# A change to a kernel

A Trainium2 kernel in raw Bass. Each change is traced through the code before it is run; then its result is given, and at the end why.

## The inputs

From the reference program:

~~~python
kernel_name = 'mk_conv_preact_d2_conv_nchw384_r2_e15f68'
~~~

The reference program's inputs, by name, type and shape:

~~~text
x: float32 [16, 192, 32, 32]
L0_conv_in_proj_w: float32 [844, 192]
L0_conv_conv_w: float32 [448, 1, 3, 3]
L0_conv_conv_b: float32 [448]
L0_conv_dt_bias: float32 [12]
L0_conv_A_log: float32 [12]
L0_conv_D: float32 [12]
L0_conv_norm_w: float32 [384]
L0_conv_norm_b: float32 [384]
L0_conv_out_proj_w: float32 [192, 384]
L1_conv_W_proj: float32 [416, 192]
L1_conv_b_proj: float32 [416]
L1_conv_A_log: float32 [192, 16]
L1_conv_D: float32 [192]
L1_conv_dt_bias: float32 [192]
L1_conv_W_out: float32 [192, 192]
L1_conv_b_out: float32 [192]
~~~

## The kernel

This version passes the check below. Parts that the changes do not touch are left out, as marked.

~~~python
from contextlib import ExitStack
import concourse.bass as bass
from concourse import mybir
ALU = mybir.AluOpType
ACT = mybir.ActivationFunctionType
F32 = mybir.dt.float32
BF16 = mybir.dt.bfloat16
AX_X = mybir.AxisListType.X
P = 128
B, C, H, W = 16, 192, 32, 32
L = H * W
Q = 128
NCH = L // Q
CB_ = C - P
GROUP = 6
NG = C // GROUP
GEPS = 1e-5
LEPS = 1e-5
DI = 384
NS = 32
NH = 12
HD = 32
XM = DI // P
CONVD = DI + 2 * NS
PROJ0 = 2 * DI + 2 * NS + NH
ZD = DI + NH
HPB = 4
NRB = NH // HPB
MASKED = -1e30
S1 = 16
PROJ1 = 2 * C + 2 * S1
DG = P // S1
NDG = C // DG
HALF = L // 2
CPH = HALF // Q
UNITS = 2 * NDG
SLOTS = UNITS
FILLS = 9
FILL_AT = (4, 4, 5, 5, 6, 6, 7, 8, 9)
CONV_AT = 6
TAPS = (6, 6, 6, 6, 6, 6, 5, 5, 4, 3, 3, 3, 4)
CONV_GROUPS = ((0, 0), (1, 0), (3, 0), (2, 0), (0, 1), (1, 1), (2, 1))
SSD_AT = 14
SSD_LAST = 9
PRE_AT = SSD_AT + 2 * (NCH - 1) + SSD_LAST
P1_AT = (4, 4, 5, 5, 6, 7)
END_AT = (37, 10)
COL_DB, COL_D, COL_B, COL_C = C, 2 * P, 2 * C, 2 * C + P
WCOLS = 2 * C + 2 * P
PIECE = (0, 2)
MID = 1
P1_TILES = (("dA", 0), ("xdB", 0), ("xdB", 1), ("xA", 0), ("B", 0), ("C", 0), ("dA", 1), ("xA", 1), ("B", 1), ("C", 1))
EARLY = 6
RING = 4
HRING = 3
CRING = 3
MID_STORE_AT = 8
YQ = 2
YG = NDG // YQ
class Signal:
    def __init__(self, sem, per_image):
        self.sem, self.per_image = sem, per_image
    def at(self, n, k):
        return n * self.per_image + k
class Steps:
    def __init__(self, eng, raised, n):
        self.eng, self.raised, self.n, self.done = eng, raised, n, 0
    def __call__(self, ins):
        self.done += 1
        ins.then_inc(self.raised.sem, 1)
        self.eng.wait_ge(self.raised.sem, self.raised.at(self.n, self.done))
def build(nc, scratch, x_d, inw_d, cw_d, cb_d, dtb_d, alog0_d, d0_d, nw_d, nb_d, outw_d,
          wp_d, bp_d, alog1_d, d1_d, dtb1_d, wo_d, bo_d, out_d):
    with ExitStack() as ctx:
        def sb(name, shape, dt=F32):
            return ctx.enter_context(nc.sbuf_tensor(name, shape, dt))
        def sem(name):
            return ctx.enter_context(nc.semaphore(name))
        def sig(name, per_image):
            return Signal(sem(name), per_image)
        bank = [ctx.enter_context(nc.psum_tensor(f"bank{i}", [P, 512], F32)) for i in range(8)]
        B_GATE, B_OUT, B_YSUM = 0, 1, 2
        B_XY, B_CBT, B_STATE = 3, 4, 5
        B_YT, B_LAST = (6, 0), (7, 1)
        FILL_BANKS = (3, 4, 5)
        B_CSUM = 3
        ROW_BANKS = (6, 6, 7)
# ... lines 88 to 161 left out
        xcm = [sb(f"xcm{p}", [P, 3, HALF]) for p in range(2)]
        brep = [sb(f"brep{p}", [P, L]) for p in range(2)]
        crep = [sb(f"crep{p}", [P, L]) for p in range(2)]
        delta = sb("delta", [P, 3, HALF])
        u1 = sb("u1", [P, 3, HALF])
        drep = sb("drep", [P, RING, HALF])
# ... lines 168 to 227 left out
        z_ps = sig("z_ps", NCH)
        gated = sig("gated", NCH)
        o0_ps = sig("o0_ps", NCH)
        x1_ready = sig("x1_ready", 2 * NCH)
        p1_ps = sig("p1_ps", 10)
        p1_copied = sig("p1_copied", 10)
        spe_ready = sig("spe_ready", 2)
        spl_ready = sig("spl_ready", 2)
        delta_ready = sig("delta_ready", 2)
        u1_first = sig("u1_first", 1)
        u1_second = sig("u1_second", 1)
        kept_first = sig("kept_first", 16 * 6)
        kept_second = sig("kept_second", 16 * 2)
        delta_read = [sig(f"delta_read{k}", 16 * UNITS // RING) for k in range(RING)]
        u_read = [sig(f"u_read{k}", 16 * UNITS // RING) for k in range(RING)]
        w_made = sig("w_made", UNITS)
        decay_ready = sig("decay_ready", UNITS)
        scanned = sig("scanned", UNITS)
# ... lines 246 to 260 left out
        def bc(ap, shape):
            return ap.to_broadcast(shape)
        def chunk_at(s, stage):
            c, odd = divmod(s - SSD_AT - stage, 2)
            return c if not odd and 0 <= c < NCH else -1
        def passes(eng, run):
            run(-1, 1, False, False, True)
            run(0, 0, True, False, True)
            with eng.Fori(0, (B - 2) // 2) as i:
                run(2 * i + 1, 1, True, True, True)
                run(2 * i + 2, 0, True, True, True)
            run(B - 1, 1, True, True, False)
            run(B, 0, False, True, False)
# ... lines 274 to 311 left out
        def _(sp):
            n = [0]
            def load(dst, src):
                sp.dma_start(dst, src, allow_slow_non_contiguous=True).then_inc(s_wload, 16)
                n[0] += 1
            def load_x(k):
                sp.dma_start(xa[:, :], x_d[k, 0:P, :]).then_inc(x_loaded.sem, 16)
                sp.dma_start(xb[:, :], x_d[k, P:C, :]).then_inc(x_loaded.sem, 16)
# ... lines 320 to 342 left out
            for h in range(2):
                load(d1c[h * CB_:(h + 1) * CB_, 1:2], d1_d[P:C].rearrange("(p a) -> p a", a=1))
            sp.wait_ge(s_const, 1)
            load(boc[:, 0:1], bo_d[0:P].rearrange("(p a) -> p a", a=1))
            load(boc[0:CB_, 1:2], bo_d[P:C].rearrange("(p a) -> p a", a=1))
# ... lines 348 to 353 left out
            assert n[0] == NLOADS, n
            def keep(par, which, src, piece, done):
                if piece == MID:
                    for h in range(2):
                        sp.dma_start(scratch[par, which, P:C, h * HALF:(h + 1) * HALF],
                                     src[h * CB_:(h + 1) * CB_, MID, :]).then_inc(done.sem, 16)
                else:
                    h = piece // 2
                    sp.dma_start(scratch[par, which, 0:P, h * HALF:(h + 1) * HALF], src[:, piece, :]).then_inc(done.sem, 16)
            def read_repeated(b, i, par, prev):
                hf, g = i // NDG, i % NDG
                if i == 0:
                    sp.wait_ge(kept_first.sem, kept_first.at(b, 16 * 6))
                elif i >= RING or prev:
                    sp.wait_ge(scanned.sem, scanned.at(b, i - RING + 1))
                for which, (dst, read) in enumerate(((drep, delta_read), (urep, u_read))):
                    if which == 1 and i == NDG - 1:
                        sp.wait_ge(kept_second.sem, kept_second.at(b, 16 * 2))
                    src = scratch[par, which, g * DG:(g + 1) * DG, hf * HALF:(hf + 1) * HALF]
                    sp.dma_start(dst[:, i % RING, :], bc(src.unsqueeze(0), [S1, DG, HALF])).then_inc(read[i % RING].sem, 16)
            def traffic(b, par, scan, end, first, load_next):
                for s in range(SLOTS):
                    if end and s == END_AT[1] + CPH + RING + 1:
                        sp.wait_ge(out_ready.sem, out_ready.at(b - 1, NCH))
                        sp.dma_start(out_d[b - 1, 0:P, :], x1a[1 - par][:, :]).then_inc(stored.sem, 16)
                        sp.dma_start(out_d[b - 1, P:C, :], x1b[1 - par][:, :]).then_inc(stored.sem, 16)
                    if scan:
                        if s == MID_STORE_AT:
                            sp.wait_ge(delta_ready.sem, delta_ready.at(b, 2))
                            keep(par, 0, delta, 2, kept_second)
                            sp.wait_ge(u1_second.sem, u1_second.at(b, 1))
                            keep(par, 1, u1, 2, kept_second)
                        read_repeated(b, s, par, end)
                    if load_next and s == PRE_AT + RING:
                        sp.wait_ge(x1_ready.sem, x1_ready.at(b + 1, 2 * NCH))
                        load_x(b + 2)
                if first:
                    sp.wait_ge(delta_ready.sem, delta_ready.at(b + 1, 1))
                    for piece in (0, MID):
                        keep(1 - par, 0, delta, piece, kept_first)
                    sp.wait_ge(u1_first.sem, u1_first.at(b + 1, 1))
                    for piece in (0, MID):
                        keep(1 - par, 1, u1, piece, kept_first)
            traffic(-1, 1, False, False, True, True)
            traffic(0, 0, True, False, True, True)
            with sp.Fori(0, (B - 4) // 2) as i:
                traffic(2 * i + 1, 1, True, True, True, True)
                traffic(2 * i + 2, 0, True, True, True, True)
            traffic(B - 3, 1, True, True, True, True)
            traffic(B - 2, 0, True, True, True, False)
            traffic(B - 1, 1, True, True, False, False)
            traffic(B, 0, False, True, False, False)
            sp.wait_ge(stored.sem, B * 32)
        @block.gpsimd
        def _(pool):
            done = [0]
            def made_before(ins):
                done[0] += 1
                ins.then_inc(s_pool, 1)
                pool.wait_ge(s_pool, done[0])
            made_before(nc.gpsimd.memset(wt1b[CB_:CB_ + 2, :], 0.0))
            nc.gpsimd.memset(boc[:, :], 0.0).then_inc(s_const, 1)
            pool.wait_ge(s_const, 1)
            made_before(nc.gpsimd.memset(xnb[CB_:CB_ + 2, :], 1.0))
            for t in (ident, identb, maskneg):
# ... lines 419 to 442 left out
            def group_rstd(n, g):
                pool.wait_ge(gve_ready.sem, gve_ready.at(n, g + 1))
                nc.gpsimd.tensor_tensor(gr[:, :], gv[:, :], neghalf[:, :], ALU.pow).then_inc(grstd_ready.sem, 1)
            def scaled_x(n, c):
                pool.wait_ge(xt_copied.sem, xt_copied.at(n, c + 1))
                if c == 0:
                    pool.wait_ge(wend_ready.sem, wend_ready.at(n, 1))
                if c >= 2:
                    pool.wait_ge(state_ps.sem, state_ps.at(n, c - 1))
                nc.gpsimd.tensor_tensor(xw[:, c % 2, :].rearrange("p (h d) -> p h d", d=HD),
                                        xtok[:, c % 2, 0:DI].rearrange("p (h d) -> p h d", d=HD),
                                        bc(wend[:, c, :].unsqueeze(2), [P, NH, HD]), ALU.mult).then_inc(xw_ready.sem, 1)
            def attention(n, c, h0, h1):
                pool.wait_ge(row_exp.sem, row_exp.at(n, NRB * c + h1 // HPB))
                pool.wait_ge(cbt_copied.sem, cbt_copied.at(n, c + 1))
                a = att[:, c % 2, h0:h1, :]
                nc.gpsimd.tensor_tensor(a, a, bc(cbt[:, c % 2, :].unsqueeze(1), [P, h1 - h0, Q]),
                                        ALU.mult).then_inc(att_ready.sem, 1)
            def layer_rstd(n, c):
                pool.wait_ge(lve_ready.sem, lve_ready.at(n, c + 1))
                nc.gpsimd.tensor_tensor(lrs[:, c % 2:c % 2 + 1], lve[:, c % 2:c % 2 + 1], neghalf[:, 0:1],
                                        ALU.pow).then_inc(lrs_ready.sem, 1)
            def first_block(n, s):
                if s == 3:
                    group_rstd(n, 0)
                c = chunk_at(s, 1)
                if c >= 0:
                    if c < NCH - 1:
                        scaled_x(n, c)
                    attention(n, c, 0, HPB)
                c = chunk_at(s, 2)
                if c >= 0:
                    attention(n, c, HPB, NH)
                c = chunk_at(s, 4)
                if c >= 0:
                    layer_rstd(n, c)
                if s == PRE_AT + 3:
                    group_rstd(n, 1)
            def second_half(n, s, par):
                if s == 4:
                    pool.wait_ge(delta_ready.sem, delta_ready.at(n, 2))
                    nc.gpsimd.tensor_tensor(u1[:, 2, :], delta[:, 2, :], xcm[par][:, 2, :], ALU.mult).then_inc(u1_second.sem, 1)
            def states_by_c(n, i, par, prev):
                hf = i // NDG
                pool.wait_ge(scanned.sem, scanned.at(n, i + 1))
                if i == 0:
                    pool.wait_ge(p1_copied.sem, p1_copied.at(n, EARLY))
                if i == NDG:
                    pool.wait_ge(p1_copied.sem, p1_copied.at(n, 10))
                if i >= CRING or prev:
                    pool.wait_ge(y_sum_ps.sem, y_sum_ps.at(n, i - CRING + 1))
                nc.gpsimd.tensor_tensor(hc[:, i % CRING, :], hst[:, i % HRING, :], crep[par][:, hf * HALF:(hf + 1) * HALF],
                                        ALU.mult).then_inc(hc_ready.sem, 1)
            def run(b, par, scan, end, first):
                for s in range(SLOTS if scan or first else 2):
                    if s < 2:
# ... lines 499 to 508 left out
        def _(act):
# ... lines 510 to 518 left out
            for s0, d in ((0, COL_B), (S1, COL_C)):
                nc.scalar.copy(wt1b[CB_:CB_ + 1, d:d + P].rearrange("p (n d) -> p n d", d=DG),
                               bc(bbc[CB_:CB_ + 1, s0:s0 + S1].unsqueeze(2), [1, S1, DG])).then_inc(s_wev, 1)
            nc.scalar.activation(aneg0[:, :], aneg0[:, :], ACT.Exp).then_inc(s_wev, 1)
            nc.scalar.activation(aneg1[:, :], aneg1[:, :], ACT.Exp).then_inc(s_wev, 1)
# ... lines 524 to 550 left out
            def first_block(n, s, step, par, last, again):
                for k, at in enumerate(FILL_AT):
                    if s == at + 1:
                        copy_fill(n, k)
                if s == 10:
                    act.wait_ge(dtx_ready.sem, dtx_ready.at(n, 1))
                    step(nc.scalar.activation(dte[:, :, :], dtx[:, :, :], ACT.Abs))
                    nc.scalar.activation(dte[:, :, :], dte[:, :, :], ACT.Exp, scale=-1.0).then_inc(dte_ready.sem, 1)
                    act.wait_ge(dte_ready.sem, dte_ready.at(n, 1))
                    nc.scalar.activation(dtl[:, :, :], dte[:, :, :], ACT.Ln, bias=1.0).then_inc(dtl_ready.sem, 1)
                if s == 12:
                    act.wait_ge(csum_ready.sem, csum_ready.at(n, 1))
                    nc.scalar.activation(lndt[:, :, :], lndt[:, :, :], ACT.Ln).then_inc(lndt_ready.sem, 1)
                    nc.scalar.activation(cexp[:, :, :, :], csum[:, :, :, :], ACT.Exp).then_inc(cexp_ready.sem, 1)
                    nc.scalar.activation(wend[:, :, :], wend[:, :, :], ACT.Exp).then_inc(wexp_ready.sem, 1)
                c = chunk_at(s, 6)
                if c >= 0:
                    act.wait_ge(yt_ps.sem, yt_ps.at(n, c + 1))
                    if c >= 2:
                        act.wait_ge(o0_ps.sem, o0_ps.at(n, c - 1))
                    for m in range(XM):
                        ins = nc.scalar.activation(yzt[:, c % 2, m, :], bank[B_CBT][:, (m + 1) * Q:(m + 2) * Q],
                                                   ACT.Identity, bias=nbc[:, m:m + 1], scale=nwc[:, m:m + 1])
                    ins.then_inc(yt_made.sem, 1)
                c = chunk_at(s, 2)
                if c >= 0:
                    exp_rows(n, c, 1)
                    exp_rows(n, c, 2)
                c = chunk_at(s, 1)
                if c >= 0:
                    exp_rows(n, c, 0)
                    act.wait_ge(xt_ps.sem, xt_ps.at(n, c + 1))
                    if c >= 2:
                        act.wait_ge(xw_ready.sem, xw_ready.at(n, c - 1))
                        act.wait_ge(state_ps.sem, state_ps.at(n, c - 1))
                    nc.scalar.copy(xtok[:, c % 2, :], bank[B_XY][:, 0:DI + NS]).then_inc(xt_copied.sem, 1)
                    act.wait_ge(cb_ps.sem, cb_ps.at(n, c + 1))
                    if c >= 2:
                        act.wait_ge(att_ready.sem, att_ready.at(n, 2 * (c - 1)))
                    nc.scalar.copy(cbt[:, c % 2, :], bank[B_CBT][:, 0:Q]).then_inc(cbt_copied.sem, 1)
                for k in range(EARLY):
                    if s == PRE_AT + P1_AT[k] + 1:
                        copy_projected(n, k, par, last, again)
                if s == PRE_AT + 6:
                    softplus_parts(n, 0, step)
            def silu(n, s):
                if s in SILU_AT:
                    half = SILU_AT.index(s)
                    act.wait_ge(conv_done.sem, conv_done.at(n, (4, 7)[half]))
                    for m in range(XM):
                        v = xs[m][:, half * HALF:(half + 1) * HALF]
                        nc.scalar.activation(v, v, ACT.Silu, bias=cb[:, m:m + 1]).then_inc(silu_done.sem, 1)
                    if half == 0:
                        for h in range(2):
                            for k, dst in enumerate((bs, cs_)):
                                r = 64 * h + NS * k
                                nc.scalar.activation(dst[:, h * HALF:(h + 1) * HALF], bcacc[r:r + NS, :], ACT.Silu,
                                                     bias=cb[r:r + NS, XM:XM + 1]).then_inc(silu_done.sem, 1)
                    nc.scalar.preload_act_table_set(EXP_LN)
            def copy_projected(n, k, par, last, again):
                act.wait_ge(p1_ps.sem, p1_ps.at(n, k + 1))
                if k == 0 and last:
                    act.wait_ge(kept_second.sem, kept_second.at(n - 1, 16 * 2))
                if k == 0 and again:
                    act.wait_ge(y1t_copied.sem, y1t_copied.at(n - 2, NCH))
                    act.wait_ge(hc_ready.sem, hc_ready.at(n - 2, UNITS))
                what, h = P1_TILES[k]
                ps = bank[P1_BANKS[k]]
                if what == "xdB":
                    rows_h = slice(h * CB_, (h + 1) * CB_)
                    nc.scalar.copy(xcm[par][rows_h, MID, :], ps[0:CB_, :])
                    nc.scalar.copy(delta[rows_h, MID, :], ps[CB_:P, :]).then_inc(p1_copied.sem, 1)
                else:
                    dst = {"dA": delta[:, PIECE[h], :], "xA": xcm[par][:, PIECE[h], :],
                           "B": brep[par][:, h * HALF:(h + 1) * HALF], "C": crep[par][:, h * HALF:(h + 1) * HALF]}[what]
                    nc.scalar.copy(dst, ps[:, :]).then_inc(p1_copied.sem, 1)
            def softplus_parts(n, h, step):
                cc = slice(0, 2) if h == 0 else slice(2, 3)
                act.wait_ge(p1_copied.sem, p1_copied.at(n, 3 if h == 0 else EARLY + 1))
                act.wait_ge(y_ps.sem, y_ps.at(n, NCH))
                step(nc.scalar.activation(sp_e[:, cc, :], delta[:, cc, :], ACT.Abs))
                nc.scalar.activation(sp_e[:, cc, :], sp_e[:, cc, :], ACT.Exp, scale=-1.0).then_inc(spe_ready.sem, 1)
                act.wait_ge(spe_ready.sem, spe_ready.at(n, h + 1))
                nc.scalar.activation(sp_l[:, cc, :], sp_e[:, cc, :], ACT.Ln, bias=1.0).then_inc(spl_ready.sem, 1)
            def second_half(n, s, par, step):
                for k in (EARLY, EARLY + 1):
                    if s == 1:
                        copy_projected(n, k, par, False, False)
                if s == 1:
                    softplus_parts(n, 1, step)
                for k in (EARLY + 2, EARLY + 3):
                    if s == 2 + k - EARLY - 2:
                        copy_projected(n, k, par, False, False)
            def copy_y(n, q, prev):
                hf, k = q // YQ, q % YQ
                act.wait_ge(y_sum_ps.sem, y_sum_ps.at(n, YG * (q + 1)))
                if q == 0 and prev:
                    act.wait_ge(y1t_ps.sem, y1t_ps.at(n - 1, NCH))
                nc.scalar.copy(y1[:, CPH * hf:CPH * (hf + 1), k * YG * DG:(k + 1) * YG * DG],
                               bank[B_YSUM][:, 0:CPH * YG * DG].rearrange("p (c d) -> p c d", d=YG * DG)).then_inc(y1_copied.sem, 1)
            def finish(n, s, h, par):
                j = s - END_AT[h]
# ... lines 653 to 660 left out
                if 1 <= j <= CPH:
# ... lines 662 to 665 left out
                    nc.scalar.activation(x1b[par][:, t], bank[B_LAST[h]][0:CB_, Q:2 * Q], ACT.Identity,
                                         bias=boc[0:CB_, 1:2]).then_inc(out_ready.sem, 1)
            def run(b, par, scan, end, first):
                step = Steps(act, act_steps, b + 1)
                mid_step = Steps(act, act_mid_steps, b)
                for s in range(SLOTS if scan or first else END_AT[1] + CPH + 1):
                    if scan:
                        read = delta_read[s % RING]
                        act.wait_ge(read.sem, read.at(b, 16 * (s // RING + 1)))
                        if s >= 2 or end:
                            act.wait_ge(scanned.sem, scanned.at(b, s - 1))
                        g = s % NDG
                        nc.scalar.activation(decay[:, s % 2, :], drep[:, s % RING, :], ACT.Exp,
# ... lines 679 to 701 left out
        def _(dve):
# ... lines 703 to 713 left out
            def channel_stats(t, k, n, h):
                return nc.vector.bn_stats(st[0:n, k, h, :], t[:, h * HALF:(h + 1) * HALF])
            def channel_moments():
                nc.vector.memset(spare[:, :], 0.0)
                nc.vector.bn_aggr(mv[:, 0, :], st[:, 0, :, :].rearrange("p a s -> p (a s)")).then_inc(stats_ready.sem, 1)
                nc.vector.bn_aggr(mv[0:CB_, 1, :], st[0:CB_, 1, :, :].rearrange("p a s -> p (a s)")).then_inc(stats_ready.sem, 1)
            def group_deviation(n, g, step):
                dve.wait_ge(gmean_ps.sem, gmean_ps.at(n, g + 1))
                step(nc.vector.tensor_scalar(gm[:, :], bank[3][:, 0:2], 1.0 / GROUP, None, ALU.mult))
                step(nc.vector.tensor_tensor(gd[:, :], mv[:, :, 0], gm[:, :], ALU.subtract))
                step(nc.vector.tensor_tensor(gd[:, :], gd[:, :], gd[:, :], ALU.mult))
                nc.vector.tensor_tensor(gq[:, :], gd[:, :], mv[:, :, 1], ALU.add).then_inc(gdev_ready.sem, 1)
            def group_variance(n, g):
                dve.wait_ge(gvar_ps.sem, gvar_ps.at(n, g + 1))
                nc.vector.tensor_scalar(gv[:, :], bank[4][:, 0:2], 1.0 / GROUP, GEPS, ALU.mult, ALU.add).then_inc(gve_ready.sem, 1)
            def normalise_groups(n, g, ta, tb):
                dve.wait_ge(grstd_ready.sem, grstd_ready.at(n, g + 1))
                nc.vector.tensor_scalar(xna[:, :], ta, gm[:, 0:1], gr[:, 0:1], ALU.subtract, ALU.mult).then_inc(xn_ready.sem, 1)
                nc.vector.tensor_scalar(xnb[0:CB_, :], tb, gm[0:CB_, 1:2], gr[0:CB_, 1:2],
                                        ALU.subtract, ALU.mult).then_inc(xn_ready.sem, 1)
# ... lines 734 to 750 left out
            def softplus(v, e, l, u, out, step):
                step(nc.vector.tensor_scalar(u, e, 1.0, None, ALU.add))
                step(nc.vector.scalar_tensor_tensor(u, u, -1.0, e, ALU.add, ALU.subtract))
                step(nc.vector.tensor_tensor(u, l, u, ALU.subtract))
                return nc.vector.scalar_tensor_tensor(out, v, 0.0, u, ALU.max, ALU.add)
            def carry_state(n, c, step):
                sv = state[:, :].rearrange("p (h d) -> p h d", d=HD)
                dve.wait_ge(state_ps.sem, state_ps.at(n, c + 1))
                if c == 0:
                    nc.vector.tensor_copy(state[:, :], bank[B_STATE][0:NS, 0:DI]).then_inc(state_ready.sem, 1)
                    return
                step(nc.vector.tensor_tensor(sv, sv, bc(cexp[0:NS, 1, c, :].unsqueeze(2), [NS, NH, HD]), ALU.mult))
                nc.vector.tensor_tensor(state[:, :], state[:, :], bank[B_STATE][0:NS, 0:DI], ALU.add).then_inc(state_ready.sem, 1)
            def from_state(n, c):
                dve.wait_ge(inter_ps.sem, inter_ps.at(n, c))
                nc.vector.tensor_tensor(yint[:, c % 2, :].rearrange("p (h d) -> p h d", d=HD),
                                        bank[B_STATE][:, 0:DI].rearrange("p (h d) -> p h d", d=HD),
                                        bc(cexp[:, 0, c, :].unsqueeze(2), [P, NH, HD]), ALU.mult).then_inc(yint_ready.sem, 1)
# ... lines 769 to 783 left out
            def normalise(n, c):
                dve.wait_ge(lrs_ready.sem, lrs_ready.at(n, c + 1))
                nc.vector.tensor_scalar(y0[:, c % 2, :], y0[:, c % 2, :], lmv[:, c % 2, 0:1], lrs[:, c % 2:c % 2 + 1],
                                        ALU.subtract, ALU.mult).then_inc(ynorm_ready.sem, 1)
            def gate(n, c):
                dve.wait_ge(yt_made.sem, yt_made.at(n, c + 1))
                dve.wait_ge(z_ps.sem, z_ps.at(n, c + 1))
                yz = yzt[:, c % 2, :, :].rearrange("p m q -> p (m q)")
                nc.vector.tensor_tensor(yz, yz, bank[B_GATE][:, 0:DI], ALU.mult).then_inc(gated.sem, 1)
            def residual(n, c, par):
                dve.wait_ge(o0_ps.sem, o0_ps.at(n, c + 1))
                t = slice(c * Q, (c + 1) * Q)
                nc.vector.tensor_tensor(x1a[par][:, t], bank[B_OUT][:, 0:Q], xa[:, t], ALU.add).then_inc(x1_ready.sem, 1)
                nc.vector.tensor_tensor(x1b[par][:, t], bank[B_OUT][0:CB_, Q:2 * Q], xb[:, t], ALU.add).then_inc(x1_ready.sem, 1)
# ... lines 798 to 852 left out
            def first_block_later(n, s, step, par, again):
                if s == 0:
                    dve.wait_ge(x_loaded.sem, x_loaded.at(n, 32))
                    for h in range(2):
                        channel_stats(xa, 0, P, h)
                        ins = channel_stats(xb, 1, CB_, h)
                    step(ins)
                    channel_moments()
                if 0 <= s - CONV_AT < len(TAPS):
                    for k in range(sum(TAPS[:s - CONV_AT]), sum(TAPS[:s - CONV_AT + 1])):
                        conv_tap(n, k, step)
                c = chunk_at(s, SSD_LAST)
                if c in (CPH - 1, NCH - 1):
                    h = c // CPH
                    dve.wait_ge(x1_ready.sem, x1_ready.at(n, 2 * (c + 1)))
                    channel_stats(x1a[par], 0, P, h)
                    ins = channel_stats(x1b[par], 1, CB_, h)
                    if h:
                        step(ins)
                        channel_moments()
                if s == PRE_AT + 7:
                    softplus_piece(n, 0, step)
                if s == PRE_AT + 8:
                    dve.wait_ge(delta_ready.sem, delta_ready.at(n, 1))
                    dve.wait_ge(p1_copied.sem, p1_copied.at(n, 4))
                    nc.vector.tensor_tensor(u1[:, 0:2, :], delta[:, 0:2, :], xcm[par][:, 0:2, :], ALU.mult).then_inc(u1_first.sem, 1)
            def softplus_piece(n, h, step):
                cc = slice(0, 2) if h == 0 else slice(2, 3)
                dve.wait_ge(spl_ready.sem, spl_ready.at(n, h + 1))
                d = delta[:, cc, :]
                softplus(d, sp_e[:, cc, :], sp_l[:, cc, :], u1[:, cc, :], d, step).then_inc(delta_ready.sem, 1)
            def inputs(b, i, par):
                hf = i // NDG
                if i == 0:
                    dve.wait_ge(p1_copied.sem, p1_copied.at(b, EARLY))
                if i == NDG:
                    dve.wait_ge(p1_copied.sem, p1_copied.at(b, 10))
                read = u_read[i % RING]
                dve.wait_ge(read.sem, read.at(b, 16 * (i // RING + 1)))
                w = urep[:, i % RING, :]
                nc.vector.tensor_tensor(w, w, brep[par][:, hf * HALF:(hf + 1) * HALF], ALU.mult).then_inc(w_made.sem, 1)
            def scan_unit(n, i, prev):
                hf, g = i // NDG, i % NDG
                dve.wait_ge(decay_ready.sem, decay_ready.at(n, i + 1))
                dve.wait_ge(w_made.sem, w_made.at(n, i + 1))
                if i >= HRING or prev:
                    dve.wait_ge(hc_ready.sem, hc_ready.at(n, i - HRING + 1))
                    if HRING <= i < NDG + HRING:
                        dve.wait_ge(carried.sem, carried.at(n, i - HRING + 1))
                if hf:
                    dve.wait_ge(carried.sem, carried.at(n, g + 1))
                nc.vector.tensor_tensor_scan(hst[:, i % HRING, :], decay[:, i % 2, :], urep[:, i % RING, :],
                                             carry[:, g:g + 1] if hf else 0.0, ALU.mult, ALU.add).then_inc(scanned.sem, 1)
            def run(b, par, scan, end, first):
                step = Steps(dve, dve_steps, b + 1)
                mid_step = Steps(dve, dve_mid_steps, b)
                for s in range(SLOTS if scan or first else END_AT[1] + CPH + 1):
# ... lines 910 to 912 left out
                        if end:
                            scan_unit(b - 1, UNITS - 1, False)
                    elif scan:
                        scan_unit(b, s - 1, end)
                    if scan:
                        inputs(b, s, par)
                        if s == 3:
                            softplus_piece(b, 1, mid_step)
                    if first:
                        first_block_later(b + 1, s, step, 1 - par, end)
                assert not first or step.done == DVE_STEPS, step.done
            passes(dve, run)
        @block.tensor
        def _(pe):
# ... lines 927 to 934 left out
            def mm(out, lhsT, rhs, start, stop):
                return nc.tensor.matmul(out, lhsT, rhs, start=start, stop=stop, skip_group_check=True)
            def group_sum(out, stats):
                for m in range(2):
                    mm(out[:, m:m + 1], ga[:, m * P:(m + 1) * P], stats[0], True, False)
                    ins = mm(out[:, m:m + 1], gb[:, m * P:(m + 1) * P], stats[1], False, True)
                return ins
            def group_means(n, g):
                pe.wait_ge(stats_ready.sem, stats_ready.at(n, 2 * g + 2))
                group_sum(bank[3], (mv[:, 0, 0:1], mv[0:CB_, 1, 0:1])).then_inc(gmean_ps.sem, 1)
            def group_variances(n, g):
                pe.wait_ge(gdev_ready.sem, gdev_ready.at(n, g + 1))
                group_sum(bank[4], (gq[:, 0:1], gq[0:CB_, 1:2])).then_inc(gvar_ps.sem, 1)
# ... lines 948 to 972 left out
            def rows(n, c, r):
                ps = bank[ROW_BANKS[r]]
                for k in range(HPB):
                    h = HPB * r + k
                    nc.tensor.matmul(ps[:, k * Q:(k + 1) * Q], bc(csum[:, 0, c, h:h + 1], [P, P]), ident[:, :],
                                     start=(k == 0), stop=False, is_transpose=True, skip_group_check=True)
                mm(ps[:, :].rearrange("p (h q) -> p h q", q=Q), identb[:, :],
                   bc(maskneg[:, :].unsqueeze(1), [P, HPB, Q]), False, True).then_inc(row_ps.sem, 1)
            def transposed_x(n, c):
                t = slice(c * Q, (c + 1) * Q)
                if c == CPH:
                    pe.wait_ge(silu_done.sem, silu_done.at(n, 2 * XM + 4))
                if c >= 2:
                    pe.wait_ge(y0_ready.sem, y0_ready.at(n, c - 1))
                for m in range(XM):
                    nc.tensor.transpose(bank[B_XY][:, m * P:(m + 1) * P], xs[m][:, t], ident[:, :])
                nc.tensor.transpose(bank[B_XY][:, DI:DI + NS], bs[:, t], ident[0:NS, 0:NS]).then_inc(xt_ps.sem, 1)
            def b_by_c(n, c):
                t = slice(c * Q, (c + 1) * Q)
                if c >= 1:
                    pe.wait_ge(cbt_copied.sem, cbt_copied.at(n, c))
                if c >= 3:
                    pe.wait_ge(yt_made.sem, yt_made.at(n, c - 2))
                mm(bank[B_CBT][:, 0:Q], bs[:, t], cs_[:, t], True, True).then_inc(cb_ps.sem, 1)
            def own_state(n, c):
                pe.wait_ge(xw_ready.sem, xw_ready.at(n, c + 1))
                if c >= 1:
                    pe.wait_ge(yint_ready.sem, yint_ready.at(n, c))
                mm(bank[B_STATE][0:NS, 0:DI], xtok[:, c % 2, DI:DI + NS], xw[:, c % 2, :], True, True).then_inc(state_ps.sem, 1)
            def from_state(n, c):
                pe.wait_ge(state_ready.sem, state_ready.at(n, c))
                mm(bank[B_STATE][:, 0:DI], cs_[:, c * Q:(c + 1) * Q], state[:, :], True, True).then_inc(inter_ps.sem, 1)
# ... lines 1005 to 1017 left out
            def transposed_y(n, c):
                pe.wait_ge(ynorm_ready.sem, ynorm_ready.at(n, c + 1))
                if c + 2 < NCH:
                    pe.wait_ge(cbt_copied.sem, cbt_copied.at(n, c + 3))
                else:
                    pe.wait_ge(yt_made.sem, yt_made.at(n, c))
                for m in range(XM):
                    ins = nc.tensor.transpose(bank[B_CBT][:, (m + 1) * Q:(m + 2) * Q],
                                              y0[:, c % 2, m * P:(m + 1) * P], ident[:, :])
                ins.then_inc(yt_ps.sem, 1)
            def gate(n, c):
                t = slice(c * Q, (c + 1) * Q)
                if c >= 1:
                    pe.wait_ge(gated.sem, gated.at(n, c))
                for m in range(XM):
                    o = bank[B_GATE][:, m * Q:(m + 1) * Q]
                    mm(o, wt0a[:, m * P:(m + 1) * P], xna[:, t], True, False)
                    ins = mm(o, wt0b[:, m * P:(m + 1) * P], xnb[0:CB_, t], False, True)
                ins.then_inc(z_ps.sem, 1)
            def projected(n, c):
                pe.wait_ge(gated.sem, gated.at(n, c + 1))
                if c >= 1:
                    pe.wait_ge(x1_ready.sem, x1_ready.at(n, 2 * c))
                for m, w in enumerate((P, CB_)):
                    for j in range(XM):
                        ins = mm(bank[B_OUT][0:w, m * Q:(m + 1) * Q], wo0[:, j, m * P:m * P + w], yzt[:, c % 2, j, :],
                                 j == 0, j == XM - 1)
                ins.then_inc(o0_ps.sem, 1)
            def first_block(n, s, again):
                if s == 1:
                    if again is not None:
                        pe.wait_ge(p1_copied.sem, p1_copied.at(n - 1, EARLY))
                    group_means(n, 0)
                if s == 2:
                    group_variances(n, 0)
                for k, at in enumerate(FILL_AT):
                    if s == at:
                        if k == 0 and again is not None:
                            pe.wait_ge(p1_copied.sem, p1_copied.at(n - 1, 10))
                        fill(n, k)
                if s == 11:
                    pe.wait_ge(da_ready.sem, da_ready.at(n, 1))
                    pe.wait_ge(fill_copied.sem, fill_copied.at(n, FILLS))
                    w = NCH * NH
                    mm(bank[B_CSUM][:, 0:w], upper[:, :], da0[:, :, :].rearrange("p c h -> p (c h)"), True, True)
                    mm(bank[B_CSUM][:, w:2 * w], ones[:, :], da0[:, :, :].rearrange("p c h -> p (c h)"), True, True).then_inc(cs_ps.sem, 1)
                c = chunk_at(s, 0)
                if c >= 0:
                    if c == 0:
                        pe.wait_ge(silu_done.sem, silu_done.at(n, XM + 4))
                        pe.wait_ge(csum_ready.sem, csum_ready.at(n, 1))
                    b_by_c(n, c)
                    if c >= 1:
                        pe.wait_ge(row_exp.sem, row_exp.at(n, NRB * c - 1))
                    rows(n, c, 0)
                for stage, job in ((2, own_state), (6, gate), (8, projected), (0, transposed_x)):
                    c = chunk_at(s, stage)
                    if c >= 0 and (stage != 2 or c < NCH - 1):
                        job(n, c)
                c = chunk_at(s, 1)
                if c >= 0:
                    if c >= 1:
                        from_state(n, c)
                    pe.wait_ge(row_exp.sem, row_exp.at(n, NRB * c + 1))
                    rows(n, c, 1)
                for stage, job in ((3, chunk_output), (5, transposed_y)):
                    if chunk_at(s, stage) >= 0:
                        job(n, chunk_at(s, stage))
                if c >= 0:
                    if c >= 1:
                        pe.wait_ge(row_exp.sem, row_exp.at(n, NRB * c))
                    rows(n, c, 2)
                if s == PRE_AT + 1:
                    group_means(n, 1)
                if s == PRE_AT + 2:
                    group_variances(n, 1)
                for k in range(EARLY):
                    if s == PRE_AT + P1_AT[k]:
                        if k == 0:
                            pe.wait_ge(xn_ready.sem, xn_ready.at(n, 4))
                        if k == 3 and again is not None:
                            pe.wait_ge(out_ready.sem, out_ready.at(n - 1, CPH))
                        project(n, k)
            def project(n, k):
                what, h = P1_TILES[k]
                o = bank[P1_BANKS[k]]
                c0 = {"xA": 0, "xdB": P, "dA": COL_D, "B": COL_B, "C": COL_C}[what]
                t = slice(h * HALF, (h + 1) * HALF)
                mm(o[:, :], wt1a[:, c0:c0 + P], xna[:, t], True, False)
                mm(o[:, :], wt1b[:, c0:c0 + P], xnb[:, t], False, True).then_inc(p1_ps.sem, 1)
            def second_half(n, s):
                if s == 0:
                    pe.wait_ge(p1_copied.sem, p1_copied.at(n, EARLY))
                    project(n, EARLY)
                    project(n, EARLY + 1)
                if s == 1:
                    project(n, EARLY + 2)
                if s == 2:
                    pe.wait_ge(p1_copied.sem, p1_copied.at(n, EARLY + 1))
                    project(n, EARLY + 3)
            def sum_states(n, i, prev):
                g = i % YG
                if g == 0:
                    q = i // YG
                    if q:
                        pe.wait_ge(y1_copied.sem, y1_copied.at(n, q))
                    elif prev:
                        pe.wait_ge(y1_copied.sem, y1_copied.at(n - 1, 2 * YQ))
                pe.wait_ge(hc_ready.sem, hc_ready.at(n, i + 1))
                for c in range(CPH):
                    o = c * YG * DG + g * DG
                    ins = mm(bank[B_YSUM][:, o:o + DG], hc[:, i % CRING, c * Q:(c + 1) * Q], sel[:, :], True, True)
                ins.then_inc(y_sum_ps.sem, 1)
            def finish(n, s, h, par):
# ... lines 1132 to 1141 left out
                if 1 <= j <= CPH:
# ... lines 1143 to 1160 left out
                    ins.then_inc(o1_ps.sem, 1)
            def run(b, par, scan, end, first):
                for s in range(SLOTS if scan or first else END_AT[1] + CPH + 1):
                    if s < 3:
# ... lines 1165 to 1168 left out
                    if end:
                        if scan and s == END_AT[1]:
                            pe.wait_ge(p1_copied.sem, p1_copied.at(b, 10))
                        finish(b - 1, s, 1, 1 - par)
                        if s == SSD_AT + 5:
# ... lines 1174 to 1181 left out
            passes(pe, run)
EXP_LN = "natural_log_exp_and_others"
NLOADS = 57
PREPS = 8
DVE_STEPS = 95
ACT_STEPS = 2
DVE_MID_STEPS = 3
ACT_MID_STEPS = 1
FILL_TILES = {0: (0, 0), 1: (0, 1), 2: (1, 0), 3: (1, 1), 7: (2, 0), 8: (2, 1)}
SILU_AT = (12, 19)
TINY = 1.1754944e-38
_INS = [("x", (B, C, L)), ("L0_conv_in_proj_w", (PROJ0, C)), ("L0_conv_conv_w", (CONVD, 9)),
        ("L0_conv_conv_b", (CONVD,)), ("L0_conv_dt_bias", (NH,)), ("L0_conv_A_log", (NH,)),
        ("L0_conv_D", (NH,)), ("L0_conv_norm_w", (DI,)), ("L0_conv_norm_b", (DI,)),
# ... lines 1196 to 1198 left out
def kernel(**inputs):
# ... lines 1200 to 1205 left out
    for name, shape in _INS:
        a = _np.ascontiguousarray(inputs[name]).reshape(shape)
        arrays[f"in_{name}_dram"] = a
        args.append(nc.dram_tensor(f"in_{name}_dram", shape, _mybir.dt.from_np(a.dtype), kind="ExternalInput").ap())
    args.append(nc.dram_tensor("out_0_dram", (B, C, L), _mybir.dt.float32, kind="ExternalOutput").ap())
    scratch = nc.dram_tensor("scratch", (2, 2, C, L), _mybir.dt.float32, kind="Internal").ap()
# ... lines 1212 to 1215 left out
~~~

## The check

Each version is built for the chip and then run in the instruction-level simulator with its race detector on. The run must end, and the outputs must be finite and agree with the reference within bounds. A version can fail by a data race, a semaphore race, a deadlock, NaN or inf, wrong values, a read of memory that it has not written, or a refusal by the build. The simulator fills memory that was never written with NaN and refuses most reads of bytes that still belong to an earlier tile.

## Change 1, to the kernel above

~~~diff
--- before.py
+++ after.py
@@ -43,18 +43,19 @@
 SSD_AT = 14
 SSD_LAST = 9
 PRE_AT = SSD_AT + 2 * (NCH - 1) + SSD_LAST
-P1_AT = (4, 4, 5, 5, 6, 7)
+P1_AT = (4, 4, 5, 6, 8, 9, 10)
 END_AT = (37, 10)
 COL_DB, COL_D, COL_B, COL_C = C, 2 * P, 2 * C, 2 * C + P
 WCOLS = 2 * C + 2 * P
 PIECE = (0, 2)
 MID = 1
-P1_TILES = (("dA", 0), ("xdB", 0), ("xdB", 1), ("xA", 0), ("B", 0), ("C", 0), ("dA", 1), ("xA", 1), ("B", 1), ("C", 1))
-EARLY = 6
+P1_TILES = (("dA", 0), ("xA", 0), ("B", 0), ("C", 0), ("xdB", 0), ("xdB", 1), ("dA", 1), ("xA", 1), ("B", 1), ("C", 1))
+K_XA, K_B, K_C, K_MID, K_D2, K_X2 = 2, 3, 4, 6, 7, 8
+K_ALL = len(P1_TILES)
+MID_STORE_AT, LAST_STORE_AT = 6, 8
 RING = 4
 HRING = 3
 CRING = 3
-MID_STORE_AT = 8
 YQ = 2
 YG = NDG // YQ
 class Signal:
@@ -231,12 +232,13 @@
         x1_ready = sig("x1_ready", 2 * NCH)
         p1_ps = sig("p1_ps", 10)
         p1_copied = sig("p1_copied", 10)
-        spe_ready = sig("spe_ready", 2)
-        spl_ready = sig("spl_ready", 2)
-        delta_ready = sig("delta_ready", 2)
+        spe_ready = sig("spe_ready", 3)
+        spl_ready = sig("spl_ready", 3)
+        delta_ready = sig("delta_ready", 3)
         u1_first = sig("u1_first", 1)
-        u1_second = sig("u1_second", 1)
-        kept_first = sig("kept_first", 16 * 6)
+        u1_later = sig("u1_later", 2)
+        kept_first = sig("kept_first", 16 * 2)
+        kept_mid = sig("kept_mid", 16 * 4)
         kept_second = sig("kept_second", 16 * 2)
         delta_read = [sig(f"delta_read{k}", 16 * UNITS // RING) for k in range(RING)]
         u_read = [sig(f"u_read{k}", 16 * UNITS // RING) for k in range(RING)]
@@ -363,10 +365,12 @@
             def read_repeated(b, i, par, prev):
                 hf, g = i // NDG, i % NDG
                 if i == 0:
-                    sp.wait_ge(kept_first.sem, kept_first.at(b, 16 * 6))
+                    sp.wait_ge(kept_first.sem, kept_first.at(b, 16 * 2))
                 elif i >= RING or prev:
                     sp.wait_ge(scanned.sem, scanned.at(b, i - RING + 1))
                 for which, (dst, read) in enumerate(((drep, delta_read), (urep, u_read))):
+                    if which == 1 and i == P // DG - 1:
+                        sp.wait_ge(kept_mid.sem, kept_mid.at(b, 16 * 4))
                     if which == 1 and i == NDG - 1:
                         sp.wait_ge(kept_second.sem, kept_second.at(b, 16 * 2))
                     src = scratch[par, which, g * DG:(g + 1) * DG, hf * HALF:(hf + 1) * HALF]
@@ -378,22 +382,22 @@
                         sp.dma_start(out_d[b - 1, 0:P, :], x1a[1 - par][:, :]).then_inc(stored.sem, 16)
                         sp.dma_start(out_d[b - 1, P:C, :], x1b[1 - par][:, :]).then_inc(stored.sem, 16)
                     if scan:
-                        if s == MID_STORE_AT:
-                            sp.wait_ge(delta_ready.sem, delta_ready.at(b, 2))
-                            keep(par, 0, delta, 2, kept_second)
-                            sp.wait_ge(u1_second.sem, u1_second.at(b, 1))
-                            keep(par, 1, u1, 2, kept_second)
+                        for at, piece, kept in ((MID_STORE_AT, MID, kept_mid), (LAST_STORE_AT, 2, kept_second)):
+                            if s == at:
+                                sp.wait_ge(delta_ready.sem, delta_ready.at(b, piece + 1))
+                                keep(par, 0, delta, piece, kept)
+                                sp.wait_ge(u1_later.sem, u1_later.at(b, piece))
+                                keep(par, 1, u1, piece, kept)
                         read_repeated(b, s, par, end)
                     if load_next and s == PRE_AT + RING:
                         sp.wait_ge(x1_ready.sem, x1_ready.at(b + 1, 2 * NCH))
                         load_x(b + 2)
                 if first:
-                    sp.wait_ge(delta_ready.sem, delta_ready.at(b + 1, 1))
-                    for piece in (0, MID):
-                        keep(1 - par, 0, delta, piece, kept_first)
                     sp.wait_ge(u1_first.sem, u1_first.at(b + 1, 1))
-                    for piece in (0, MID):
-                        keep(1 - par, 1, u1, piece, kept_first)
+                    keep(1 - par, 1, u1, 0, kept_first)
+                    if scan:
+                        sp.wait_ge(scanned.sem, scanned.at(b, UNITS - RING + 1))
+                    keep(1 - par, 0, delta, 0, kept_first)
             traffic(-1, 1, False, False, True, True)
             traffic(0, 0, True, False, True, True)
             with sp.Fori(0, (B - 4) // 2) as i:
@@ -479,14 +483,16 @@
                 if s == PRE_AT + 3:
                     group_rstd(n, 1)
             def second_half(n, s, par):
-                if s == 4:
-                    pool.wait_ge(delta_ready.sem, delta_ready.at(n, 2))
-                    nc.gpsimd.tensor_tensor(u1[:, 2, :], delta[:, 2, :], xcm[par][:, 2, :], ALU.mult).then_inc(u1_second.sem, 1)
+                for piece in (MID, 2):
+                    if s == piece + 1:
+                        pool.wait_ge(delta_ready.sem, delta_ready.at(n, piece + 1))
+                        pool.wait_ge(p1_copied.sem, p1_copied.at(n, (K_MID, K_X2)[piece - 1]))
+                        nc.gpsimd.tensor_tensor(u1[:, piece, :], delta[:, piece, :], xcm[par][:, piece, :], ALU.mult).then_inc(u1_later.sem, 1)
             def states_by_c(n, i, par, prev):
                 hf = i // NDG
                 pool.wait_ge(scanned.sem, scanned.at(n, i + 1))
                 if i == 0:
-                    pool.wait_ge(p1_copied.sem, p1_copied.at(n, EARLY))
+                    pool.wait_ge(p1_copied.sem, p1_copied.at(n, K_C))
                 if i == NDG:
                     pool.wait_ge(p1_copied.sem, p1_copied.at(n, 10))
                 if i >= CRING or prev:
@@ -588,10 +594,10 @@
                     if c >= 2:
                         act.wait_ge(att_ready.sem, att_ready.at(n, 2 * (c - 1)))
                     nc.scalar.copy(cbt[:, c % 2, :], bank[B_CBT][:, 0:Q]).then_inc(cbt_copied.sem, 1)
-                for k in range(EARLY):
+                for k in range(len(P1_AT) - 1):
                     if s == PRE_AT + P1_AT[k] + 1:
                         copy_projected(n, k, par, last, again)
-                if s == PRE_AT + 6:
+                if s == PRE_AT + 5:
                     softplus_parts(n, 0, step)
             def silu(n, s):
                 if s in SILU_AT:
@@ -610,6 +616,7 @@
             def copy_projected(n, k, par, last, again):
                 act.wait_ge(p1_ps.sem, p1_ps.at(n, k + 1))
                 if k == 0 and last:
+                    act.wait_ge(kept_mid.sem, kept_mid.at(n - 1, 16 * 4))
                     act.wait_ge(kept_second.sem, kept_second.at(n - 1, 16 * 2))
                 if k == 0 and again:
                     act.wait_ge(y1t_copied.sem, y1t_copied.at(n - 2, NCH))
@@ -625,22 +632,21 @@
                            "B": brep[par][:, h * HALF:(h + 1) * HALF], "C": crep[par][:, h * HALF:(h + 1) * HALF]}[what]
                     nc.scalar.copy(dst, ps[:, :]).then_inc(p1_copied.sem, 1)
             def softplus_parts(n, h, step):
-                cc = slice(0, 2) if h == 0 else slice(2, 3)
-                act.wait_ge(p1_copied.sem, p1_copied.at(n, 3 if h == 0 else EARLY + 1))
+                cc = slice(h, h + 1)
+                act.wait_ge(p1_copied.sem, p1_copied.at(n, (1, K_MID, K_D2)[h]))
                 act.wait_ge(y_ps.sem, y_ps.at(n, NCH))
                 step(nc.scalar.activation(sp_e[:, cc, :], delta[:, cc, :], ACT.Abs))
                 nc.scalar.activation(sp_e[:, cc, :], sp_e[:, cc, :], ACT.Exp, scale=-1.0).then_inc(spe_ready.sem, 1)
                 act.wait_ge(spe_ready.sem, spe_ready.at(n, h + 1))
                 nc.scalar.activation(sp_l[:, cc, :], sp_e[:, cc, :], ACT.Ln, bias=1.0).then_inc(spl_ready.sem, 1)
             def second_half(n, s, par, step):
-                for k in (EARLY, EARLY + 1):
-                    if s == 1:
+                if s == 0:
+                    softplus_parts(n, MID, step)
+                for k in range(K_MID, K_ALL):
+                    if s == k - K_MID:
                         copy_projected(n, k, par, False, False)
                 if s == 1:
-                    softplus_parts(n, 1, step)
-                for k in (EARLY + 2, EARLY + 3):
-                    if s == 2 + k - EARLY - 2:
-                        copy_projected(n, k, par, False, False)
+                    softplus_parts(n, 2, step)
             def copy_y(n, q, prev):
                 hf, k = q // YQ, q % YQ
                 act.wait_ge(y_sum_ps.sem, y_sum_ps.at(n, YG * (q + 1)))
@@ -870,21 +876,21 @@
                     if h:
                         step(ins)
                         channel_moments()
+                if s == PRE_AT + 6:
+                    softplus_piece(n, 0, step)
                 if s == PRE_AT + 7:
-                    softplus_piece(n, 0, step)
-                if s == PRE_AT + 8:
                     dve.wait_ge(delta_ready.sem, delta_ready.at(n, 1))
-                    dve.wait_ge(p1_copied.sem, p1_copied.at(n, 4))
-                    nc.vector.tensor_tensor(u1[:, 0:2, :], delta[:, 0:2, :], xcm[par][:, 0:2, :], ALU.mult).then_inc(u1_first.sem, 1)
+                    dve.wait_ge(p1_copied.sem, p1_copied.at(n, K_XA))
+                    nc.vector.tensor_tensor(u1[:, 0, :], delta[:, 0, :], xcm[par][:, 0, :], ALU.mult).then_inc(u1_first.sem, 1)
             def softplus_piece(n, h, step):
-                cc = slice(0, 2) if h == 0 else slice(2, 3)
+                cc = slice(h, h + 1)
                 dve.wait_ge(spl_ready.sem, spl_ready.at(n, h + 1))
                 d = delta[:, cc, :]
                 softplus(d, sp_e[:, cc, :], sp_l[:, cc, :], u1[:, cc, :], d, step).then_inc(delta_ready.sem, 1)
             def inputs(b, i, par):
                 hf = i // NDG
                 if i == 0:
-                    dve.wait_ge(p1_copied.sem, p1_copied.at(b, EARLY))
+                    dve.wait_ge(p1_copied.sem, p1_copied.at(b, K_B))
                 if i == NDG:
                     dve.wait_ge(p1_copied.sem, p1_copied.at(b, 10))
                 read = u_read[i % RING]
@@ -916,8 +922,9 @@
                         scan_unit(b, s - 1, end)
                     if scan:
                         inputs(b, s, par)
-                        if s == 3:
-                            softplus_piece(b, 1, mid_step)
+                        for piece in (MID, 2):
+                            if s == piece:
+                                softplus_piece(b, piece, mid_step)
                     if first:
                         first_block_later(b + 1, s, step, 1 - par, end)
                 assert not first or step.done == DVE_STEPS, step.done
@@ -1046,7 +1053,7 @@
             def first_block(n, s, again):
                 if s == 1:
                     if again is not None:
-                        pe.wait_ge(p1_copied.sem, p1_copied.at(n - 1, EARLY))
+                        pe.wait_ge(p1_copied.sem, p1_copied.at(n - 1, K_MID))
                     group_means(n, 0)
                 if s == 2:
                     group_variances(n, 0)
@@ -1091,10 +1098,12 @@
                     group_means(n, 1)
                 if s == PRE_AT + 2:
                     group_variances(n, 1)
-                for k in range(EARLY):
+                for k in range(len(P1_AT)):
                     if s == PRE_AT + P1_AT[k]:
                         if k == 0:
                             pe.wait_ge(xn_ready.sem, xn_ready.at(n, 4))
+                        if k == K_MID:
+                            pe.wait_ge(p1_copied.sem, p1_copied.at(n, K_B))
                         if k == 3 and again is not None:
                             pe.wait_ge(out_ready.sem, out_ready.at(n - 1, CPH))
                         project(n, k)
@@ -1107,14 +1116,14 @@
                 mm(o[:, :], wt1b[:, c0:c0 + P], xnb[:, t], False, True).then_inc(p1_ps.sem, 1)
             def second_half(n, s):
                 if s == 0:
-                    pe.wait_ge(p1_copied.sem, p1_copied.at(n, EARLY))
-                    project(n, EARLY)
-                    project(n, EARLY + 1)
+                    pe.wait_ge(p1_copied.sem, p1_copied.at(n, K_C))
+                    project(n, K_D2)
                 if s == 1:
-                    project(n, EARLY + 2)
+                    pe.wait_ge(p1_copied.sem, p1_copied.at(n, K_MID))
+                    project(n, K_X2)
                 if s == 2:
-                    pe.wait_ge(p1_copied.sem, p1_copied.at(n, EARLY + 1))
-                    project(n, EARLY + 3)
+                    pe.wait_ge(p1_copied.sem, p1_copied.at(n, K_D2))
+                    project(n, K_X2 + 1)
             def sum_states(n, i, prev):
                 g = i % YG
                 if g == 0:
@@ -1185,8 +1194,8 @@
 PREPS = 8
 DVE_STEPS = 95
 ACT_STEPS = 2
-DVE_MID_STEPS = 3
-ACT_MID_STEPS = 1
+DVE_MID_STEPS = 6
+ACT_MID_STEPS = 2
 FILL_TILES = {0: (0, 0), 1: (0, 1), 2: (1, 0), 3: (1, 1), 7: (2, 0), 8: (2, 1)}
 SILU_AT = (12, 19)
 TINY = 1.1754944e-38
~~~

### Trace

**Step 1. The hunks in order.**
- Constants: `P1_AT` grows to seven entries, `P1_TILES` is reordered, `EARLY` gives way to `K_*`, and the stores come at s = 6 and 8.
- Signals: `spe_ready`, `spl_ready` and `delta_ready` become 3 per image. `u1_second` becomes `u1_later` (2). `kept_first` becomes 32, and `kept_mid` (64) is new.
- SP `read_repeated`: `kept_first` at 32, and a `kept_mid` wait at i = 15.
- SP `traffic`: two store points. The tail stores only piece 0, u1 before delta, with a `scanned` wait between.
- Pool: `second_half` works on MID and 2 at s = 2 and 3; `states_by_c` waits `K_C`.
- ACT: copies k = 0..5 early and k = 6..9 at s = 0..3. Softplus is per piece. A `kept_mid` wait is added at k = 0.
- DVE: softplus piece 0 at `PRE_AT + 6`, product of piece 0 at `+ 7`, pieces 1 and 2 at s = 1 and 2 of the next run.
- PE: k = 0..6 early, 7..9 later, with new `p1_copied` waits.
- Step counts: 6 for DVE, 2 for ACT.

**Step 2. Tile numbers against the K constants.** The new order is dA0, xA0, B0, C0, xdB0, xdB1, dA1, xA1, B1, C1. The counts after copying are xA0 = 2, B0 = 3, C0 = 4, both xdB = 6, dA1 = 7, xA1 = 8. They match `K_XA, K_B, K_C, K_MID, K_D2, K_X2 = 2, 3, 4, 6, 7, 8`. NDG = 192 / 8 = 24, SLOTS = 48, PRE_AT = 14 + 14 + 9 = 37. PE projects at s = 41, 41, 42, 43, 45, 46, 47, then 7, 8, 9 at s = 0, 1, 2. ACT copies at 42, 42, 43, 44, 46, 47, then 0, 1, 2, 3. Every index occurs once and in order on both engines, and 47 lies inside the 48 slots.

**Step 3. Does drep or urep slot 0 get overwritten early?** `read_repeated` at i = 0 waits only for `kept_first`. Slot 0 last held unit 44 of the previous image. In the old code `u1_first` was raised at DVE s = 45, after `scan_unit(b, 44)` in the same slot. Now it is raised at s = 44, where only unit 43 has been scanned, so that hidden order is gone. The new line `sp.wait_ge(scanned.sem, scanned.at(b, UNITS - RING + 1))` waits for 48b + 45, unit 44 inclusive. It stands on SP before the next run's i = 0 read, which restores the order. At b = 0 the `scan` flag is true; at b = -1 no earlier unit exists. DVE reaches unit 44 without anything that SP has yet to issue, since all 48 reads precede the tail, so this wait cannot deadlock.

**Step 4. Are the scratch rows written before they are read?** Half 0 rows 0:128 belong to g = 0..15 and need piece 0. Rows 128:192 start at i = 16 and need MID. At i = 15, which = 1, SP waits for `kept_mid` = 64, which is four DMAs of 16 (delta and u1, two halves each). Reads 16 and up are issued later. At i = 23 SP waits for `kept_second` = 32, before i = 24 reads piece 2. At i = 40..47 the MID rows of half 1 are covered too. Each wait is for the full total of the image, and SP waits for each total before the next image's DMAs on that semaphore are issued.

**Step 5. The late pieces, first trip b = 0.** ACT s = 0: `softplus_parts(n, MID)` waits p1_copied 6, made at slot 47 of the previous run. DVE s = 1 runs piece 1 and raises delta_ready to 2. ACT s = 1 copies k = 7 and does softplus 2, which needs p1_copied 7 from s = 0. DVE s = 2 raises 3. Pool s = 2 and 3 wait delta_ready 2 and 3 and p1_copied 6 and 8, then raise `u1_later` to 1 and 2. SP at s = 6 waits delta_ready 2 and u1_later 1; at s = 8 it waits 3 and 2. Reads 0..5 have been issued by then, so the DVE work at s = 1 and 2 does not need SP past its wait. A middle image adds only multiples of 3 and 2. The last, b = 15, has `scan` true and the same trips.

**Step 6. Reuse of delta and u1.** ACT copy k = 0 of image n writes delta[:, 0]. It waits `kept_mid` and `kept_second` of n - 1. Who covers `kept_first` of n - 1? SP waited for it before issuing any delta_read of that image, and ACT waited for those reads. For delta[:, MID] at k = 4, `kept_mid` covers the DMA, and SP had waited for `u1_later` before storing u1, so Pool's read of delta is over. DVE's scratch use of u1[:, 1] and u1[:, 2] follows `spl_ready`, which follows ACT's waits. u1[:, 0] at DVE s = 43 follows u_read of this run, itself behind `kept_first`. SP's tail needs delta piece 0 finished: `u1_first` follows `delta_ready.at(n, 1)` on DVE.

**Step 7. Operand waits moved earlier.** `inputs` at i = 0 waits 3, and brep half 0 is tile 3. `states_by_c` waits 4, and crep half 0 is tile 4. The product of piece 0 waits 2, and xA0 is tile 2. Units from 24 on still wait for 10. Overwriting xcm, brep and crep of this parity remains behind `hc_ready.at(n - 2, UNITS)` and `y1t_copied`.

**Step 8. PSUM banks.** k = 6 waits 3 copies, k = 7 waits 4, k = 8 waits 6, k = 9 waits 7. The wait is safe if a tile's bank was last held by a tile within its count. `P1_BANKS` is in left-out lines, unaltered. The first six had no copy wait between them before; old k = 6..8 waited for all six, and k = 9 for seven. The counts 3 and 4 are weaker than before, and the printed lines cannot confirm them. Bank 3 at `group_means` still waits 6, and `fill` and finish still wait 10. No printed line shows a conflict. As no bank can be assigned, this remains a risk and not a finding.

**Step 9. Could PE and ACT cycle?** PE slot 47 needs copy 3 (ACT slot 43). PE s = 1 needs copy 6 (slot 47). PE s = 2 needs copy 7 (ACT s = 0), which needs p1_ps 7 from PE slot 47. ACT s = 0 needs delta_read of unit 0, hence SP's tail, hence DVE slot 45. No loop is formed. The last projection stays at PE s = 2, so the life of xna and xnb does not grow.

**Step 10. Step counters.** `softplus` steps three times per piece: piece 0 leaves `DVE_STEPS` alone, and pieces 1 and 2 give 6 mid steps. ACT has one step per piece, so 2 mid steps. Slices such as `u1[:, 0, :]` are legal two-dimensional SBUF operands. The buffers `sp_e` and `sp_l` are declared out of sight; `y_ps` still guards them, and their last use moves from DVE s = 3 to s = 2.

**Step 11. Weighing.** The riskiest access is the repeated read into slot 0, closed by the `scanned` wait of `UNITS - RING + 1`. The remaining doubt is the unseen bank assignment behind the counts 3 and 4. The forecast is that the version passes.

Verdict before the run: it passes the check (chance of passing: 82 in 100).

### Result

The version passed the check.

## Why change 1 passed

A near version failed with a data race:

~~~text
RaceCondition: Single-core race (core 0)
WRITE(drep) without proper synchronization with prior op READ(drep) which is Activation instruction #485, but this WRITE is only synchronized with Activation instructions through #483. The current op is SDMA packets on HWDGE queue of SP (qSPDynamicHW) engines 0,1,2,3,4,5,6,7,8,9,10,11,12,13,14,15 (#169 on engine 0).
Prior Instruction I-3686 : ACT Activation wait:S[scanned]>=43 out=[dt.float32@decay_set:[[1024, 128], [1, 512]]] in=[dt.float32@drep_set:[[2048, 128], [1, 512]], 0, dt.float32@aneg1_set+20:[[24, 128], [1, 1]], 0] func=ActivationFunctionType.Exp  update:S[decay_ready]++1
[cut]
~~~

From that version to this one:

~~~diff
--- before.py
+++ after.py
@@ -394,8 +394,9 @@
                         load_x(b + 2)
                 if first:
-                    sp.wait_ge(delta_ready.sem, delta_ready.at(b + 1, 1))
-                    keep(1 - par, 0, delta, 0, kept_first)
                     sp.wait_ge(u1_first.sem, u1_first.at(b + 1, 1))
                     keep(1 - par, 1, u1, 0, kept_first)
+                    if scan:
+                        sp.wait_ge(scanned.sem, scanned.at(b, UNITS - RING + 1))
+                    keep(1 - par, 0, delta, 0, kept_first)
             traffic(-1, 1, False, False, True, True)
             traffic(0, 0, True, False, True, True)
~~~

The weak place is SP's first repeated read of an image. At `i == 0`, `read_repeated` waits only for `kept_first`, then overwrites `drep` slot 0, which held unit 44 of the image before (44 % 4 = 0).

In the passing kernel the protection was indirect. `u1_first` was raised at `PRE_AT + 8` = 45, after `scan_unit(b, 44)`, and that scan waits for `decay_ready` of unit 44, which ACT raises after reading the slot. The change moves the product to `PRE_AT + 7` = 44, where DVE has issued scans only up to unit 43.

The near version waits for nothing more. Its message names SP's write of `drep` against an ACT `Exp` with `wait:S[scanned]>=43`. `scanned.at(0, s - 1)` = 43 gives s = 44, so this is unit 44 of image 0, and its operand has slot 0's offset. Order reached only "instructions through #483" (likely unit 43's decay); the read is #485.

The differing lines add `sp.wait_ge(scanned.sem, scanned.at(b, UNITS - RING + 1))`: 48b + 45, unit 44 included, on SP before the next image's reads. The deciding rule, that a slot's rewrite must wait for its last reader, comes from the code's own waits and the message.

On a chip. No chip run of this version is shown, and a pass in the simulator leaves that open.

The trace in hindsight. Step 3 decided it. It asked about slot 0, saw that `u1_first` had moved from DVE slot 45 to 44, and closed the question with the 48b + 45 wait. It spoke of the scan and did not spell out ACT's read of `drep`, which the message names; `decay_ready` links the two.

The recounted slots, tile counts (2, 3, 4, 6, 7, 8), DMA totals (32, 64, 32) and step counts (6 and 2) agree with the code.

Step 8 rested on the left-out `P1_BANKS`. The pass settles in the simulator that the copy waits of 3 and 4 suffice; the printed lines still do not show why. Step 10 also left the declarations of `sp_e` and `sp_l` unseen.

To carry over. When a signal is raised earlier to start work sooner, list the buffer reuses that its old, later position ordered by accident, and check that each ring slot's first rewrite in the next image still waits for that slot's last reader.
